# A change to a kernel

A Trainium2 kernel in Tile for eight cores. Each change is traced through the code before it is run; then its result is given, and at the end why.

## The inputs

From the reference program:

~~~python
kernel_name = 'mk_xattn_seq_d2_seqx_r8_20038a'
~~~

The reference program's inputs, by name, type and shape, before any split over the cores:

~~~text
x: bfloat16 [64, 64, 256]
ctx_2048: bfloat16 [64, 64, 256]
L0_xattn_Wg: bfloat16 [32, 64]
L0_xattn_bg: bfloat16 [32]
L0_xattn_Wtheta: bfloat16 [32, 64]
L0_xattn_btheta: bfloat16 [32]
L0_xattn_Wphi: bfloat16 [32, 64]
L0_xattn_bphi: bfloat16 [32]
L0_xattn_Wz: bfloat16 [64, 32]
L0_xattn_bz: bfloat16 [64]
L0_xattn_gamma: bfloat16 [64]
L0_xattn_beta: bfloat16 [64]
L1_xattn_ln1_w: bfloat16 [256]
L1_xattn_ln1_b: bfloat16 [256]
L1_xattn_ln2_w: bfloat16 [256]
L1_xattn_ln2_b: bfloat16 [256]
L1_xattn_maa_x: bfloat16 [256]
L1_xattn_maa_w1: bfloat16 [256, 160]
L1_xattn_maa_w2: bfloat16 [5, 32, 256]
L1_xattn_maa_stack: bfloat16 [5, 256]
L1_xattn_time_decay: bfloat16 [256]
L1_xattn_decay_w1: bfloat16 [256, 64]
L1_xattn_decay_w2: bfloat16 [64, 256]
L1_xattn_faaaa: bfloat16 [32, 8]
L1_xattn_Wr: bfloat16 [256, 256]
L1_xattn_Wk: bfloat16 [256, 256]
L1_xattn_Wv: bfloat16 [256, 256]
L1_xattn_Wg: bfloat16 [256, 256]
L1_xattn_Wo: bfloat16 [256, 256]
L1_xattn_gn_w: bfloat16 [256]
L1_xattn_gn_b: bfloat16 [256]
L1_xattn_ffn_maa_k: bfloat16 [256]
L1_xattn_ffn_maa_r: bfloat16 [256]
L1_xattn_ffn_Wk: bfloat16 [256, 256]
L1_xattn_ffn_Wr: bfloat16 [256, 256]
L1_xattn_ffn_Wv: bfloat16 [256, 256]
~~~

## The kernel

This version passes the check below.

~~~python
import ml_dtypes
import numpy as np
import concourse.bass as bass
from concourse import mybir
from concourse.kernels.custom_comms.operand import get_peer_info
from concourse.libnrt import PhysicalAddress, logical_to_physical_core_id
ALU = mybir.AluOpType
AF = mybir.ActivationFunctionType
AX = mybir.AxisListType
BF = mybir.dt.bfloat16
F32 = mybir.dt.float32
B, C, CI, E = 8, 64, 32, 256
EPS = 1e-5
GROUPS = [list(range(8))]
def input_shard_spec():
    ranks = ("core_a", "core_b", "hbm")
    return {"x": (ranks, None, None), "ctx_2048": (ranks, None, None)}
def _constants():
    p = np.arange(128)
    ident = np.eye(128)
    blk = (p[:, None] // 8 == p[None, :] // 8).astype(np.float64)
    cols = {}
    parts = []
    at = 0
    def put(name, a):
        nonlocal at
        cols[name] = (at, at + a.shape[1])
        parts.append(a)
        at += a.shape[1]
    put("ident", ident)
    put("ones", np.ones((128, 128)))
    put("mean", np.full((128, 128), 1 / 256))
    put("ctr", ident - 1 / 256)
    put("nmean", np.full((128, 128), -1 / 256))
    put("blk", blk)
    put("blkm", blk / 8)
    put("c8", ident - blk / 8)
    for d in range(8):
        put(f"ce{d}", blk * ((p[None, :] % 8 == d) - 1 / 8))
    return np.concatenate(parts, 1).astype(ml_dtypes.bfloat16), cols
def kernel(tc, ins, outs):
    nc = tc.nc
    V, S, G, T = nc.vector, nc.scalar, nc.gpsimd, nc.tensor
    mm = T.matmul
    table, cols = _constants()
    ctab = nc.inline_tensor(table, name="ctab")
    L0 = lambda n: ins["L0_xattn_" + n]
    L1 = lambda n: ins["L1_xattn_" + n]
    with tc.sbuf_pool(name="w", bufs=1) as wp:
        qbc = lambda ap: ap.rearrange("p q (b c) -> p q b c", b=B)
        def ps(shape, dtype=F32):
            return pp.tile(shape, dtype, name="mm")
        def sb(name, shape, dtype=BF):
            return wp.tile(shape, dtype, name=name)
        w0 = tc.sbuf_pool(name="w0", bufs=1)
        t0 = tc.sbuf_pool(name="t0", bufs=2)
        w0p, tp = w0.__enter__(), t0.__enter__()
        def sb0(name, shape, dtype=BF):
            return w0p.tile(shape, dtype, name=name)
        xa = sb0("xa", [128, 4, E])
        ca = sb0("ca", [128, 4, E])
        wph = sb0("wph", [32, 2, 64])
        wth = sb0("wth", [32, 2, 64])
        wg0 = sb0("wg0", [32, 2, 64])
        bph = sb0("bph", [32, 1])
        wz = sb0("wz", [64, 32])
        con = sb("con", [128, table.shape[1]])
        K = lambda n: con[:, cols[n][0] : cols[n][1]]
        dup = lambda ap: ap.unsqueeze(1).to_broadcast([32, 2, 64])
        nc.sync.dma_start(out=wph[:], in_=dup(L0("Wphi")[:, :]))
        nc.scalar.dma_start(out=wth[:], in_=dup(L0("Wtheta")[:, :]))
        nc.sync.dma_start(out=ca[:], in_=ins["ctx_2048"].rearrange("b c e -> (b c) e").rearrange("(g p) e -> p g e", p=128))
        nc.scalar.dma_start(out=con[:, 0:256], in_=ctab[:, 0:256])
        nc.sync.dma_start(out=xa[:], in_=ins["x"].rearrange("b c e -> (b c) e").rearrange("(g p) e -> p g e", p=128))
        nc.scalar.dma_start(out=bph[:], in_=L0("bphi").rearrange("(a b) -> a b", b=1))
        nc.sync.dma_start(out=wz[:], in_=L0("Wz")[:, :])
        nc.scalar.dma_start(out=wg0[:], in_=dup(L0("Wg")[:, :]))
        wraw = {}
        for i, n in enumerate(("Wv", "Wk", "Wr", "Wg", "Wo", "ffn_Wk", "ffn_Wr", "ffn_Wv")):
            wraw[n] = sb("r_" + n, [128, 2, E])
            nc.sync.dma_start(out=wraw[n][:], in_=L1(n).rearrange("(k p) e -> p k e", p=128))
        amat = sb0("amat", [128, 2, 64])
        gmat = sb0("gmat", [128, 2, 64])
        gz = sb0("gz", [128, 4, 2, 2, 66])
        V.memset(amat[:], 0.0)
        V.memset(gmat[:], 0.0)
        G.memset(gz[:, :, :, :, 64:65], 1.0)
        S.preload_act_table_set("exp_and_others")
        vr = sb("vr", [32, E])
        names = ["ln1_w", "ln1_b", "ln2_w", "ln2_b", "maa_x", "time_decay", "gn_w", "gn_b", "ffn_maa_k", "ffn_maa_r"]
        row = {n: i for i, n in enumerate(names)}
        for n, i in row.items():
            G.dma_start(out=vr[i : i + 1, :], in_=L1(n).rearrange("(a e) -> a e", a=1))
        row["u"] = 10
        G.dma_start(out=vr[10:11, :], in_=L1("faaaa").rearrange("h s -> (h s)").rearrange("(a e) -> a e", a=1))
        row["stack"] = 11
        G.dma_start(out=vr[11:16, :], in_=L1("maa_stack")[:, :])
        for j in range(2):
            G.dma_start(out=vr[16 + 8 * j : 24 + 8 * j, :], in_=ins["ctx_2048"][:, j, :])
        gb = sb("gb", [128, 2, 64])
        G.dma_start(out=gb[:, 0], in_=L0("gamma").rearrange("(a e) -> a e", a=1).to_broadcast([128, 64]))
        G.dma_start(out=gb[:, 1], in_=L0("beta").rearrange("(a e) -> a e", a=1).to_broadcast([128, 64]))
        s0 = sb("s0", [128, 2, B, 8])
        for h in range(2):
            G.dma_start(
                out=s0[:, h],
                in_=ins["ctx_2048"]
                .rearrange("b c e -> b (c e)")[:, 512 + 1024 * h : 1536 + 1024 * h]
                .rearrange("b (p d) -> p b d", d=8),
            )
        w1 = sb("w1", [128, 2, 384])
        V.memset(w1[:].bitcast(F32), 0.0)
        w2 = sb("w2", [128, 3, E])
        V.memset(w2[:].bitcast(F32), 0.0)
        oneb = sb("oneb", [128, 1], F32)
        V.memset(oneb[:], 0.0)
        for half in range(2):
            V.memset(oneb[64 * half + 32 : 64 * half + 33], 30.0)
        for h in range(2):
            nc.sync.dma_start(
                out=w1[:, h, 0:320].rearrange("p (i k) -> p i k", k=64)[:, :, 0:32],
                in_=L1("maa_w1")[128 * h : 128 * h + 128, :].rearrange("p (i k) -> p i k", k=32),
            )
        for half in range(2):
            n = 3 - half
            nc.sync.dma_start(
                out=w2[64 * half : 64 * half + 32, 0:n, :],
                in_=L1("maa_w2")[half::2].rearrange("i k e -> k i e"),
            )
            nc.sync.dma_start(
                out=w2[64 * half + 32 : 64 * half + 33, 0:n, :], in_=L1("maa_stack")[half::2].unsqueeze(0),
            )
        dw1 = sb("dw1", [128, 2, 64])
        nc.sync.dma_start(out=dw1[:], in_=L1("decay_w1").rearrange("(h p) o -> p h o", h=2))
        dw2 = sb("dw2", [65, E])
        nc.sync.dma_start(out=dw2[64:65, :], in_=L1("time_decay").rearrange("(a e) -> a e", a=1))
        nc.sync.dma_start(out=dw2[0:64, :], in_=L1("decay_w2")[:, :])
        nc.sync.dma_start(out=con[:, 256:], in_=ctab[:, 256:])
        pp0 = tc.psum_pool(name="ps0", bufs=3)
        pq0 = pp0.__enter__()
        p0 = lambda tag, shape, bufs, dtype=F32: pq0.tile(shape, dtype, name=tag, bufs=bufs)
        idle = sb0("idle", [128, 512])
        V.memset(idle[:], 0.0)
        pwarm = p0("t", [128, 512], 2)
        for i in range(10):
            mm(pwarm[:], lhsT=idle[:, 0:128], rhs=idle[:], start=True, stop=True)
        pa = p0("f", [128, 66], 4)
        mm(pa[:, 0:64], lhsT=wph[:].rearrange("k a b -> k (a b)"), rhs=wth[:, 0], start=True, stop=True)
        mm(pa[:, 64:65], lhsT=wth[:].rearrange("k a b -> k (a b)"), rhs=bph[:], start=True, stop=True)
        for j in range(2):
            V.tensor_copy(amat[64 * j : 64 * j + 64, j], pa[64 * j : 64 * j + 64, 0:64])
        qb = sb("qb", [128, 1], F32)
        V.tensor_copy(qb[:], pa[:, 64:65])
        pz = p0("f", [32, 64], 4, BF)
        T.transpose(pz[:], wz[:], K("ident")[0:64, 0:64])
        wzt = sb0("wzt", [32, 64])
        V.tensor_copy(wzt[:], pz[:])
        pm = p0("f", [128, 64], 4)
        mm(pm[:], lhsT=wg0[:].rearrange("k a b -> k (a b)"), rhs=wzt[:].rearrange("k (c q) -> k q c", q=4), start=True, stop=True)
        for j in range(2):
            V.tensor_copy(gmat[64 * j : 64 * j + 64, j], pm[64 * j : 64 * j + 64, :])
        qts = [sb0(f"qt{i}", [128, 2, E]) for i in range(2)]
        for i in range(2):
            pq = p0("f", [128, 2, E], 4)
            mm(pq[:], lhsT=amat[:].rearrange("k a b -> k (a b)"), rhs=ca[:, 2 * i : 2 * i + 2, :], start=True, stop=True)
            S.activation(qts[i][:], pq[:], AF.Identity, bias=qb[:])
        def mix(n, w, i):
            width = w.shape[2]
            cur, prv = sb(f"mc_{n}", [128, 2, width]), sb(f"mp_{n}", [128, 2, width])
            for h in range(2):
                G.tensor_scalar(cur[:, h, 0:width], w[:, h], der[:, i, h : h + 1], None, ALU.mult)
                G.tensor_scalar(prv[:, h, 0:width], w[:, h], col(n, h), None, ALU.mult)
            mixed[n] = (cur, prv)
        wys = sb("wys", [128, 2, 2, 4, 2, 4, 16])
        pstat = p0("stat", [1, 256], 1)
        pairs = B // 2
        pfs, ets = {}, {}
        def scores(g):
            pf = [p0("f", [128, 2, E], 4) for _ in range(2)]
            for h in range(2):
                for bb in range(2):
                    hp = slice(64 * bb, 64 * bb + 64)
                    mm(pf[bb][:, h], lhsT=qts[g // 2][hp, g % 2, h * 128 : h * 128 + 128], rhs=xa[hp, g, :], start=True, stop=True)
                    pfs[g, bb] = pf[bb]
        def top(g, bb):
            nm = tp.tile([128, 2], F32, name="nm", bufs=4)
            V.tensor_reduce(nm[:], pfs[g, bb][:], AX.X, ALU.max, negate=True)
            return nm
        def expo(g, bb, nm):
            et = tp.tile([128, 2, E], BF, name="et", bufs=4)
            for h in range(2):
                S.activation(et[:, h], pfs[g, bb][:, h], AF.Exp, bias=nm[:, h : h + 1])
            ets[g, bb] = et
        def values(g):
            pg = p0("t", [128, 2, 2, 128], 2)
            for gg in range(2):
                for jh in range(2):
                    mm(pg[:, gg, jh], lhsT=xa[:, g + gg, jh * 128 : jh * 128 + 128],
                       rhs=gmat[:].rearrange("k a b -> k (a b)"), start=True, stop=True)
            S.copy(gz[:, g : g + 2].rearrange("p g j b l -> p (g j) b l")[:, :, :, 0:64],
                   pg[:].rearrange("p g j (b l) -> p (g j) b l", b=2))
        def turned(g, bb):
            pt = p0("t", [128, 2, E], 2, BF)
            for jh in range(2):
                for ih in range(2):
                    T.transpose(pt[:, jh, ih * 128 : ih * 128 + 128], ets[g, bb][:, ih, jh * 128 : jh * 128 + 128], K("ident"))
            return pt
        def stats(g):
            pair = wys[:, g // 2].rearrange("p s q h b c -> p s q h (b c)")[:, :, :, :, 32 * (g % 2) : 32 * (g % 2) + 32]
            for h in range(2):
                mm(pstat[:], lhsT=K("ones")[:, 0:1], rhs=pair[:, :, :, h].rearrange("p s q n -> p (s q) n"),
                   start=g + h == 0, stop=g + h == 4)
        scores(0)
        nms = [top(0, bb) for bb in range(2)]
        values(0)
        for bb in range(2):
            expo(0, bb, nms[bb])
        scores(1)
        mixed = {}
        for g in range(pairs):
            nxt = g + 1 < pairs
            if g == 1:
                values(2)
            etts = []
            for bb in range(2):
                pt = turned(g, bb)
                if nxt:
                    nm = top(g + 1, bb)
                ett = tp.tile([128, 2, E], BF, name="ett", bufs=3)
                V.tensor_copy(ett[:], pt[:])
                etts.append(ett)
                if nxt:
                    expo(g + 1, bb, nm)
            pw = p0("w", [128, 2, 2, 65], 1)
            for bb in range(2):
                for ih in range(2):
                    for jh in range(2):
                        mm(pw[:, bb, ih, :], lhsT=etts[bb][:, jh, ih * 128 : ih * 128 + 128], rhs=gz[:, g, jh, bb, 0:65],
                           start=jh == 0, stop=jh == 1)
            if g + 2 < pairs:
                scores(g + 2)
            rc = tp.tile([128, 2, 2, 1], F32, name="rc")
            V.reciprocal(rc[:], pw[:, :, :, 64:65])
            for bb in range(2):
                V.tensor_tensor(
                    wys[:, g // 2, 0, :, :, 2 * (g % 2) + bb, :],
                    pw[:, bb, :, 0:64].rearrange("p h (q c) -> p q h c", q=4),
                    rc[:, bb].unsqueeze(1).to_broadcast([128, 4, 2, 16]), ALU.mult,
                )
            pair = wys[:, g // 2].rearrange("p s q h b c -> p s q h (b c)")[:, :, :, :, 32 * (g % 2) : 32 * (g % 2) + 32]
            S.activation(pair[:, 1], pair[:, 0], AF.Square)
            if g:
                stats(g - 1)
            if g == 1:
                vec = sb("vec", [128, 2, 32], F32)
                vst = sb("vst", [128, 2, 2, B])
                for h in range(2):
                    pv = p0("t", [128, 32], 2, BF)
                    T.transpose(pv[:], vr[:, h * 128 : h * 128 + 128], K("ident")[0:32, 0:32])
                    S.copy(vec[:, h], pv[:])
                    S.copy(vst[:, h].rearrange("p j b -> p (j b)"), pv[:, 16:32])
                col = lambda n, h, i=0: vec[:, h, row[n] + i : row[n] + i + 1]
                der = sb("der", [128, 5, 2], F32)
                for i, n in enumerate(("maa_x", "ffn_maa_k", "ffn_maa_r")):
                    G.tensor_scalar(der[:, i], vec[:, :, row[n]], -1.0, 1.0, ALU.mult, ALU.add)
                for i, n in enumerate(("gn_w", "gn_b")):
                    G.tensor_scalar(der[:, 3 + i], vec[:, :, row[n]], 0.5, None, ALU.mult)
                mix("maa_x", w1, 0)
                lnb = sb("lnb", [128, 2, 2])
                for i, n in enumerate(("ln2_b", "ln1_b")):
                    G.tensor_copy(lnb[:, i], vec[:, :, row[n]])
                    for h in range(2):
                        G.tensor_scalar(vst[:, h, i], vst[:, h, i], col(n, h), None, ALU.subtract)
                lnb2 = lnb[:, 0]
                b1x = sb("b1x", [128, 4, 2, 64])
                G.tensor_copy(b1x[:], lnb[:, 1].unsqueeze(1).unsqueeze(3).to_broadcast([128, 4, 2, 64]))
                blku = sb("blku", [128, 2, 128])
                for h in range(2):
                    G.tensor_scalar(blku[:, h], K("blk"), col("u", h), None, ALU.mult)
        stats(pairs - 1)
        epst = sb("epst", [128, 1], F32)
        G.memset(epst[:], EPS)
        onef = sb("onef", [8, 128], F32)
        G.memset(onef[:], 1.0 / (64 * 256))
        stat = sb("stat", [1, 8, 16], F32)
        V.tensor_reduce(stat[:], pstat[:].rearrange("p (m b c) -> p m c b", b=2, c=16), AX.X, ALU.add)
        every = sb("every", [8, 128], F32)
        spare = sb("spare", [1, 4], F32)
        S.activation(spare[:, 0:1], stat[:, 0, 0:1], AF.Abs_reciprocal_sqrt, bias=epst[0:1])
        with tc.collective(replica_groups=GROUPS, shared_outs=[every[:]], sems=1) as cc:
            (recv,) = cc.sems
            inc = cc.remote_dma_broadcast_einops(every[:], stat[:].rearrange("p m c -> p (m c)"), remote_sem=recv, repeat="R p f -> S (R p) f")
            cc.wait_inc(recv, inc, acquire=[every[:]])
        pp0.__exit__(None, None, None)
        psl = tc.psum_pool(name="ps", bufs=6)
        pp = psl.__enter__()
        wt = {}
        def turn(n, eng, scale=None):
            wt[n] = sb("t_" + n, [128, 2, E])
            pw = ps([128, 2, E], BF)
            for h in range(2):
                for k in range(2):
                    T.transpose(pw[:, h, k * 128 : k * 128 + 128], wraw[n][:, k, h * 128 : h * 128 + 128], K("ident"))
            if scale is not None:
                S.activation(wt[n][:], pw[:], AF.Copy, scale=scale)
            else:
                (V.tensor_copy if eng is V else S.copy)(wt[n][:], pw[:])
        xt = sb("xt", [128, 2, 4, 2, 64])
        for g in range(2):
            px = ps([128, 2, 256], BF)
            for h in range(2):
                for i in range(2):
                    T.transpose(px[:, h, i * 128 : i * 128 + 128], xa[:, 2 * g + i, h * 128 : h * 128 + 128], K("ident"))
            S.copy(xt[:, g], px[:].rearrange("p h (n q) -> p q h n", q=4))
        pcs = [pp.tile([128, 2, 256], F32, name="patt", bufs=2) for _ in range(2)]
        def centre(g, src, first):
            for h in range(2):
                mm(pcs[g][:, h], lhsT=K("ctr"), rhs=src[:, :, h], start=first and h == 0, stop=False)
                mm(pcs[g][:, h], lhsT=K("nmean"), rhs=src[:, :, 1 - h], start=False, stop=not first and h == 1)
        perm = lambda ap: ap.rearrange("p (c q) -> p q c", q=4)
        gexp = sb("gexp", [128, 4, 8, 16])
        G.tensor_copy(gexp[:], perm(gb[:, 0]).unsqueeze(2).to_broadcast([128, 4, 8, 16]))
        wyg = sb("wyg", [128, 2, 512])
        for n in ("Wv", "Wk"):
            turn(n, V)
        for g in range(2):
            V.tensor_tensor(wyg[:, g], wys[:, g, 0].rearrange("p q h b c -> p (q h b c)"),
                            gexp[:].rearrange("p q a c -> p (q a c)"), ALU.mult)
        for n in ("Wr", "Wg"):
            turn(n, V)
        pst = ps([128, 2, 64])
        mm(pst[:].rearrange("p s l -> p (s l)"), lhsT=onef[:], rhs=every[:], start=True, stop=True)
        pb = ps([128, 3])
        for o in range(3):
            for h in range(2):
                mm(pb[:, o : o + 1], lhsT=w1[:, h, 128 * o : 128 * o + 128], rhs=lnb[:, 1, h : h + 1], start=h == 0, stop=h == 1)
        for g in range(2):
            centre(g, xt[:, g], True)
        thb = sb("thb", [128, 3], F32)
        V.tensor_tensor(thb[:], pb[:], oneb[:].to_broadcast([128, 3]), ALU.add)
        mean, msq, var = (sb(f"bn{i}", [128, 64], F32) for i in range(3))
        v4 = lambda ap: ap.rearrange("p (q c) -> p q c", q=4)
        S.activation(msq[:], pst[:, 0], AF.Square)
        V.tensor_tensor(var[:], pst[:, 1], msq[:], ALU.subtract)
        rse = sb("rse", [128, 4, 8, 16])
        S.activation(rse[:], v4(var[:]).unsqueeze(2).to_broadcast([128, 4, 8, 16]), AF.Abs_reciprocal_sqrt, bias=epst[:])
        sh = sb("sh", [128, 3, 4, 16])
        S.copy(sh[:, 0], v4(pst[:, 0]))
        G.tensor_tensor(sh[:, 1], sh[:, 0], perm(gb[:, 0]), ALU.mult)
        G.tensor_tensor(sh[:, 2], sh[:, 1], rse[:, :, 0], ALU.mult)
        G.tensor_tensor(sh[:, 1], perm(gb[:, 1]), sh[:, 2], ALU.subtract)
        t0.__exit__(None, None, None)
        w0.__exit__(None, None, None)
        tpl = tc.sbuf_pool(name="t", bufs=1)
        tp = tpl.__enter__()
        vdram = nc.dram_tensor("vdram", [2, 128, 512], BF)
        fl = lambda ap: ap.rearrange("p q h n -> p (q h n)")
        tds, w4s = [], []
        for g in range(2):
            w4 = sb(f"w4{g}", [128, 4, 8, 16], F32)
            G.memset(w4[:, :, :, 0:1], 0.0)
            w4s.append(w4)
            td = sb(f"td{g}", [65, 4, 64])
            G.memset(td[64:65], 1.0)
            tds.append(td)
        fins = [sb(f"fin{g}", [128, 2, E]) for g in range(2)]
        def late_weights():
            turn("ffn_Wk", S)
            turn("ffn_Wr", S)
            for i, n in ((1, "k"), (2, "r")):
                cur, prv = sb(f"mc_{n}", [128, 2, E]), sb(f"mp_{n}", [128, 2, E])
                w, name = wt["ffn_W" + n], "ffn_maa_" + n
                for h in range(2):
                    S.activation(cur[:, h], w[:, h], AF.Copy, scale=der[:, i, h : h + 1])
                    S.activation(prv[:, h], w[:, h], AF.Copy, scale=col(name, h))
                mixed[name] = (cur, prv)
            turn("Wo", S)
            turn("ffn_Wv", S, 0.5)
            pw = ps([128, 2, E])
            for h in range(2):
                for o in range(2):
                    for k in range(2):
                        mm(pw[:, h, o * 128 : o * 128 + 128], lhsT=wraw["Wo"][:, k, h * 128 : h * 128 + 128],
                           rhs=K("ctr" if k == o else "nmean"), start=k == 0, stop=k == 1)
            S.copy(woc[:], pw[:])
            pb = ps([128, 2])
            for h in range(2):
                for k in range(2):
                    mm(pb[:, h : h + 1], lhsT=wt["ffn_Wk"][:, k, h * 128 : h * 128 + 128], rhs=lnb2[:, k : k + 1], start=k == 0, stop=k == 1)
            S.copy(kb[:], pb[:])
        kb = sb("kb", [128, 2], F32)
        woc = sb("woc", [128, 2, E])
        LOOP = ("ad", "sd", "rsd")
        def one(g):
            def t(name, shape, dtype=BF):
                return tp.tile(shape, dtype, name=f"{name}_{g}", bufs=2 if name in LOOP else 1)
            def rstd(parts, w, n):
                pvar = ps([128, n])
                for i, sq in enumerate(parts):
                    mm(pvar[:], lhsT=w, rhs=sq, start=i == 0, stop=i == len(parts) - 1)
                rs = t("rs", [128, n])
                S.activation(rs[:], pvar[:], AF.Abs_reciprocal_sqrt, bias=epst[:])
                return rs
            zs = t("zs", [128, 4, 2, 64])
            V.tensor_tensor(fl(zs[:]), wyg[:, g], rse[:].rearrange("p q a c -> p (q a c)"), ALU.mult)
            pc = pcs[g]
            centre(g, zs, False)
            yield
            sq = t("sq", [128, 2, 256])
            S.activation(sq[:], pc[:], AF.Square)
            us = t("un", [128, 2, 256])
            for h in range(2):
                V.tensor_scalar(us[:, h], pc[:, h], col("ln1_w", h), None, ALU.mult)
            rs = rstd([sq[:, 0], sq[:, 1]], K("mean"), 256)
            zc = t("zc", [128, 2, 256])
            S.copy(zc[:], pc[:])
            xp = t("xp", [128, 5, 2, 64])
            V.tensor_tensor(
                xp[:, 1:5].rearrange("p q h n -> p h q n"), us[:].rearrange("p h (q n) -> p h q n", q=4),
                rs[:].rearrange("p (q n) -> p q n", q=4).unsqueeze(1).to_broadcast([128, 2, 4, 64]), ALU.mult,
            )
            blocks = xp[:].rearrange("p q h (b c) -> p q (h b) c", b=4)
            V.tensor_copy(
                xp[:, 0].rearrange("p h (b c) -> p h b c", b=4)[:, :, :, 0:1],
                vst[:, :, 1, 4 * g : 4 * g + 4].unsqueeze(3),
            )
            V.tensor_copy(blocks[:, 0, :, 1:16], blocks[:, 4, :, 0:15])
            cur, prv = xp[:, 1:5], xp[:, 0:4]
            sx = t("sx", [128, 4, 2, 64])
            V.tensor_tensor(fl(sx[:]), fl(prv), fl(cur), ALU.subtract)
            xn = t("xn", [128, 4, 2, 64])
            G.tensor_tensor(fl(xn[:]), fl(cur), fl(b1x[:]), ALU.add)
            z = t("z", [128, 2, 4, 64])
            G.tensor_tensor(
                zs[:].rearrange("p q h (b c) -> p q (h b) c", b=4), zs[:].rearrange("p q h (b c) -> p q (h b) c", b=4),
                sh[:, 1].unsqueeze(2).to_broadcast([128, 4, 8, 16]), ALU.add,
            )
            G.tensor_tensor(z[:].rearrange("p h q n -> p q h n"), zs[:], xt[:, g], ALU.add)
            zf = lambda h: z[:, h].rearrange("p q n -> p (q n)")
            if g == 1:
                S.activation(spare[:, 2:3], rs[0:1, 0:1], AF.Exp)
            yield
            wc, wpv = mixed["maa_x"]
            th = t("th", [128, 3, 256])
            for a, b in ((1, 3), (0, 1)):
                pth = ps([128, b - a, 256])
                for o in range(a, b):
                    oo = slice(128 * o, 128 * o + 128)
                    for h in range(2):
                        mm(pth[:, o - a], lhsT=wc[:, h, oo], rhs=cur[:, :, h], start=h == 0, stop=False)
                    for h in range(2):
                        mm(pth[:, o - a], lhsT=wpv[:, h, oo], rhs=prv[:, :, h], start=False, stop=h == 1)
                for o in range(a, b):
                    S.activation(th[:, o], pth[:, o - a], AF.Tanh, bias=thb[:, o : o + 1])
            def mixed_inputs(which):
                pys = []
                for i, *_ in which:
                    py = ps([128, 4, 2, 64])
                    strip = slice(64 * (i % 2), 64 * (i % 2) + 64)
                    for h in range(2):
                        mm(py[:, :, h], lhsT=w2[strip, i // 2, h * 128 : h * 128 + 128], rhs=th[strip, i // 2], start=True, stop=True)
                    pys.append(py)
                out = []
                for (i, via, eng), py in zip(which, pys):
                    y = t(f"y{i}", [128, 4, 2, 64])
                    if via is S:
                        S.copy(y[:], py[:])
                        V.tensor_tensor(fl(y[:]), fl(y[:]), fl(sx[:]), ALU.mult)
                    else:
                        V.tensor_tensor(fl(y[:]), fl(py[:]), fl(sx[:]), ALU.mult)
                    if eng is None:
                        out.append(y)
                        continue
                    x5 = t(f"x5{i}", [128, 4, 2, 64])
                    eng.tensor_tensor(fl(x5[:]), fl(y[:]), fl(xn[:]), ALU.add)
                    out.append(x5)
                return out
            def project(x5, n):
                po = ps([128, 4, 2, 64])
                for h in range(2):
                    for k in range(2):
                        mm(po[:, :, h], lhsT=wt[n][:, k, h * 128 : h * 128 + 128], rhs=x5[:, :, k], start=k == 0, stop=k == 1)
                return po
            yield
            x5v, yw = mixed_inputs(((2, V, V), (1, S, None)))
            yield
            vt = t("vt", [128, 4, 2, 64])
            S.copy(vt[:], project(x5v, "Wv")[:])
            nc.scalar.dma_start(out=vdram[g], in_=fl(vt[:]))
            vrep = t("vrep", [128, 8, 512])
            src = vdram[g].rearrange("(h d) t -> h d t", d=8)
            for i in range(2):
                nc.sync.dma_start(
                    out=vrep[:, 4 * i : 4 * i + 4],
                    in_=src[:, 4 * i : 4 * i + 4].unsqueeze(1).to_broadcast([16, 8, 4, 512]),
                )
            pd = ps([64, 4, 64])
            for i, q in enumerate((3, 0, 2, 1)):
                for x in (xn, yw):
                    for k in range(2):
                        mm(pd[:, i], lhsT=dw1[:, k, :], rhs=x[:, q, k], start=x is xn and k == 0, stop=x is yw and k == 1)
            td = tds[g]
            S.activation(td[0:64].rearrange("p q n -> p (q n)"), pd[:].rearrange("p q n -> p (q n)"), AF.Tanh)
            x5k, x5r = mixed_inputs(((0, S, V), (3, S, G)))
            yield
            pe = ps([128, 4, 2, 64])
            for h in range(2):
                mm(pe[:, :, h], lhsT=dw2[:, h * 128 : h * 128 + 128], rhs=td[:], start=True, stop=True)
            ex = t("ex", [128, 10, 128])
            S.activation(
                ex[:, 2:10].rearrange("p (a b) n -> p a b n", a=2)[:, :, 0:2],
                pe[:].rearrange("p (a b) h n -> p a b (h n)", a=2), AF.Exp,
            )
            kt_ = t("kt", [128, 4, 2, 64])
            S.copy(kt_[:], project(x5k, "Wk")[:])
            V.tensor_tensor(ex[:, 1:5:3], ex[:, 2:4], ex[:, 6:8], ALU.add)
            V.tensor_tensor(ex[:, 8], ex[:, 6], ex[:, 7], ALU.add)
            V.tensor_tensor(ex[:, 0:6:5], ex[:, 2:4], ex[:, 8].unsqueeze(1).to_broadcast([128, 2, 128]), ALU.add)
            e4 = t("e4", [128, 8, 16])
            V.tensor_tensor(e4[:].rearrange("p a c -> p (a c)"), ex[:, 1], ex[:, 4], ALU.add)
            dc = t("dc", [128, 9, 128])
            S.activation(dc[:, 0:3], ex[:, 0:3], AF.Exp, scale=-1.0)
            w4 = w4s[g]
            S.activation(w4[:, :, :, 1:16], e4[:, :, 0:15].unsqueeze(1).to_broadcast([128, 4, 8, 15]), AF.Exp, scale=-1.0)
            S.activation(dc[:, 3:9], ex[:, 3:9], AF.Exp, scale=-1.0)
            q128 = lambda x: x[:].rearrange("p q h n -> p q (h n)")
            kv, vv = q128(kt_), q128(vt)
            kd = t("kd", [128, 4, 128])
            G.tensor_copy(kd[:, 3], kv[:, 3])
            V.tensor_tensor(kd[:, 0:3], kv[:, 0:3], dc[:, 0:3], ALU.mult)
            kdf = kd[:].rearrange("p q n -> p (q n)")
            def outer(i):
                ad = t("ad", [128, 4, 4, 128])
                for j in range(2):
                    V.tensor_tensor(
                        ad[:, 2 * j : 2 * j + 2].rearrange("p d q n -> p d (q n)"), vrep[:, 4 * i + 2 * j : 4 * i + 2 * j + 2],
                        kdf.unsqueeze(1).to_broadcast([128, 2, 512]), ALU.mult,
                    )
                pu = ps([128, 4, 8, 16])
                for q in range(4):
                    mm(pu[:, :, :, 1:16], lhsT=K("ident"),
                       rhs=ad[:, :, q].rearrange("p d (a c) -> p d a c", c=16)[:, :, :, 0:15], start=q == 0, stop=q == 3)
                mm(pu[:, :, :, 0].rearrange("p d (h b) -> p d h b", h=2), lhsT=K("ident"),
                   rhs=s0[:, :, 4 * g : 4 * g + 4, 4 * i : 4 * i + 4].rearrange("p h b d -> p d h b"), start=True, stop=True)
                return pu
            def scan(pu):
                sd = t("sd", [128, 4, 128])
                V.tensor_tensor_scan(
                    sd[:].rearrange("p d n -> p (d n)"), w4[:].rearrange("p d a c -> p (d a c)"),
                    pu[:].rearrange("p d a c -> p (d a c)"), 0.0, ALU.mult, ALU.add,
                )
                return sd
            yield
            rt_ = t("rt", [128, 4, 2, 64])
            S.copy(rt_[:], project(x5r, "Wr")[:])
            rv = q128(rt_)
            (x5g,) = mixed_inputs(((4, S, G),))
            yield
            pu0 = outer(0)
            yield
            rd = t("rd", [128, 4, 128])
            G.tensor_copy(rd[:, 0], rv[:, 0])
            V.tensor_tensor(rd[:, 1:4], rv[:, 1:4], dc[:, 3:6], ALU.mult)
            lag = [t(f"lag{l}", [128, 4 - l, 128]) for l in range(4)]
            V.tensor_tensor(lag[0][:], rv, kv, ALU.mult)
            V.tensor_tensor(lag[1][:], rv[:, 1:4], kv[:, 0:3], ALU.mult)
            G.tensor_tensor(lag[2][:], rv[:, 2:4], kv[:, 0:2], ALU.mult)
            for i in range(2):
                G.tensor_tensor(lag[2][:, i], lag[2][:, i], dc[:, 7 - i], ALU.mult)
            G.tensor_tensor(lag[3][:, 0], rv[:, 3], kv[:, 0], ALU.mult)
            G.tensor_tensor(lag[3][:, 0], lag[3][:, 0], dc[:, 8], ALU.mult)
            sds = [scan(pu0)]
            yield
            po = project(x5g, "Wg")
            tg = t("tg", [128, 4, 2, 64])
            S.activation(tg[:], po[:], AF.Tanh, scale=0.5)
            gs = t("gs", [128, 4, 2, 64])
            V.scalar_tensor_tensor(fl(gs[:]), fl(tg[:]), 1.0, fl(po[:]), ALU.add, ALU.mult)
            gw, gbt = t("y4", [128, 4, 2, 64]), t("gbt", [128, 2, 4, 64])
            pu1 = outer(1)
            if g == 1:
                S.activation(spare[:, 1:2], tg[0:1, 0, 0, 0:1], AF.Abs_reciprocal_sqrt, bias=epst[0:1])
            yield
            patt = pp.tile([128, 4, 128], F32, name="patt", bufs=2)
            for l in range(4):
                pl = ps([128, 4 - l, 128])
                if l:
                    mm(pl[:], lhsT=K("blk"), rhs=lag[l][:], start=True, stop=True)
                else:
                    for h in range(2):
                        hs = slice(64 * h, 64 * h + 64)
                        mm(pl[:, :, hs], lhsT=blku[:, h], rhs=lag[0][:, :, hs], start=True, stop=True)
                lv = t(f"lv{l}", [128, 4 - l, 128])
                if l < 2:
                    S.copy(lv[:], pl[:])
                    V.tensor_tensor(lv[:], lv[:], vv[:, 0 : 4 - l], ALU.mult)
                else:
                    V.tensor_tensor(lv[:], pl[:], vv[:, 0 : 4 - l], ALU.mult)
                mm(patt[:, l:4], lhsT=K("c8"), rhs=lv[:], start=l == 0, stop=False)
            sds.append(scan(pu1))
            yield
            for i in range(2):
                sd = sds[i]
                r2 = t("rsd", [128, 2, 4, 128])
                V.tensor_tensor(r2[:], rd[:].unsqueeze(1).to_broadcast([128, 2, 4, 128]),
                                sd[:, 0:2].unsqueeze(2).to_broadcast([128, 2, 4, 128]), ALU.mult)
                rest = []
                for j, eng in ((2, G), (3, V)):
                    r1 = t(f"rs{j}", [128, 4, 128])
                    eng.tensor_tensor(r1[:], rd[:], sd[:, j].unsqueeze(1).to_broadcast([128, 4, 128]), ALU.mult)
                    rest.append(r1)
                for j, rhs in ((0, r2[:, 0]), (1, r2[:, 1]), (3, rest[1][:]), (2, rest[0][:])):
                    mm(patt[:], lhsT=K(f"ce{4 * i + j}"), rhs=rhs, start=False, stop=i == 1 and j == 2)
                if i == 0:
                    yield
            for h in range(2):
                S.activation(gw[:, :, h], gs[:, :, h], AF.Copy, scale=der[:, 3, h : h + 1])
                S.activation(gbt[:, h], gs[:, :, h], AF.Copy, scale=der[:, 4, h : h + 1])
            yield
            pa2 = patt[:].rearrange("p q n -> p (q n)")
            sq = t("sq", [128, 2, 256])
            ga, ag = t("y3", [128, 4, 2, 64]), t("ag", [128, 2, 4, 64])
            halves = [slice(256 * i, 256 * i + 256) for i in range(2)]
            for c in halves:
                S.activation(sq[:, c.start // 256], pa2[:, c], AF.Square)
            V.tensor_tensor(fl(ga[:]), pa2, fl(gw[:]), ALU.mult)
            pvs = []
            for c in halves:
                pv = ps([128, 256])
                mm(pv[:], lhsT=K("blkm"), rhs=sq[:, c.start // 256], start=True, stop=True)
                pvs.append(pv)
            flat = lambda x, k: x[:, k].rearrange("p q n -> p (q n)")
            px = ps([128, 2, 256])
            for h in range(2):
                hs = slice(h * 128, h * 128 + 128)
                mm(px[:, h], lhsT=K("ident"), rhs=zc[:, h], start=h == 0, stop=False)
                for k in range(2):
                    mm(px[:, h], lhsT=woc[:, k, hs], rhs=flat(gbt, k), start=False, stop=False)
            yield
            for i in range(2):
                rs = t(f"rg{i}", [128, 256])
                S.activation(rs[:], pvs[i][:], AF.Abs_reciprocal_sqrt, bias=epst[:])
                V.tensor_tensor(
                    ag[:, :, 2 * i : 2 * i + 2].rearrange("p h q n -> p q h n"), ga[:, 2 * i : 2 * i + 2],
                    rs[:].rearrange("p (q h n) -> p q h n", q=2, h=2), ALU.mult,
                )
            yield
            for h in range(2):
                for k in range(2):
                    mm(px[:, h], lhsT=woc[:, k, h * 128 : h * 128 + 128], rhs=flat(ag, k), start=False, stop=h + k == 2)
            sq = t("sq", [128, 2, 256])
            S.activation(sq[:], px[:], AF.Square)
            us = t("un", [128, 2, 256])
            for h in range(2):
                V.tensor_scalar(us[:, h], px[:, h], col("ln2_w", h), None, ALU.mult)
            pv = ps([128, 256])
            for h in range(2):
                mm(pv[:], lhsT=K("mean"), rhs=sq[:, h], start=h == 0, stop=h == 1)
            tok = lambda ap, j: ap[:, 128 * j : 128 * j + 128]
            agf = t("x53", [128, 4, 2, 64])[:].rearrange("p (a b) h n -> p a b h n", a=2).rearrange("p a b h n -> p a (b h n)").rearrange("p a (q n) -> p a q n", q=4)
            G.tensor_tensor(agf, ag[:], gbt[:], ALU.add)
            as_tok = lambda x: x[:].rearrange("p (j b) h n -> p j (b h n)", j=2)
            p2b = as_tok(t("y0", [128, 4, 2, 64]))
            rs = t("rs", [128, 256])
            S.activation(rs[:], pv[:], AF.Abs_reciprocal_sqrt, bias=epst[:])
            if g == 1:
                S.activation(spare[:, 3:4], rs[0:1, 0:1], AF.Tanh)
            yield
            xp2 = t("xp2", [128, 2, 5, 64])
            xf = xp2[:].rearrange("p h q n -> p h (q n)")
            V.tensor_tensor(xf[:, :, 64:320], us[:], rs[:].unsqueeze(1).to_broadcast([128, 2, 256]), ALU.mult)
            b2 = xp2[:].rearrange("p h q (b c) -> p h q b c", b=4)
            V.tensor_copy(b2[:, :, 0, :, 0:1], vst[:, :, 0, 4 * g : 4 * g + 4].unsqueeze(3))
            V.tensor_copy(b2[:, :, 0, :, 1:16], b2[:, :, 4, :, 0:15])
            cur2 = lambda h: xf[:, h, 64:320]
            prv2 = lambda h: xf[:, h, 0:256]
            yield
            kc, kp = mixed["ffn_maa_k"]
            kk = t("kk", [128, 2, 256])
            for h in range(2):
                pk = ps([128, 256])
                hs = slice(h * 128, h * 128 + 128)
                for k in range(2):
                    mm(pk[:], lhsT=kc[:, k, hs], rhs=cur2(k), start=k == 0, stop=False)
                for k in range(2):
                    mm(pk[:], lhsT=kp[:, k, hs], rhs=prv2(k), start=False, stop=k == 1)
                S.activation(kk[:, h], pk[:], AF.Relu, bias=kb[:, h : h + 1])
                V.tensor_tensor(kk[:, h], kk[:, h], kk[:, h], ALU.mult)
            yield
            p2x = ps([128, 2, E])
            for j in range(2):
                for k in range(2):
                    mm(p2x[:, j, k * 128 : k * 128 + 128], lhsT=tok(zf(k), j), rhs=K("ident"), start=j + k == 0, stop=False)
                for k in range(2):
                    mm(p2x[:, j], lhsT=tok(flat(agf, k), j), rhs=wt["Wo"][:, k, :], start=False, stop=j + k == 2)
            S.copy(p2b, p2x[:])
            rc_, rp_ = mixed["ffn_maa_r"]
            tr = as_tok(t("y1", [128, 4, 2, 64]))
            for j in range(2):
                pr = ps([128, E])
                for k in range(2):
                    mm(pr[:], lhsT=lnb2[:, k : k + 1].to_broadcast([128, 128]), rhs=wt["ffn_Wr"][:, k, :], start=k == 0, stop=False)
                    mm(pr[:], lhsT=tok(cur2(k), j), rhs=rc_[:, k, :], start=False, stop=False)
                    mm(pr[:], lhsT=tok(prv2(k), j), rhs=rp_[:, k, :], start=False, stop=k == 1)
                S.activation(tr[:, j], pr[:], AF.Tanh, scale=0.5)
            yield
            fin = fins[g]
            uu = as_tok(t("y2", [128, 4, 2, 64]))
            for j in range(2):
                pf = ps([128, E])
                for k in range(2):
                    mm(pf[:], lhsT=tok(kk[:, k], j), rhs=wt["ffn_Wv"][:, k, :], start=k == 0, stop=k == 1)
                V.scalar_tensor_tensor(uu[:, j], tr[:, j], 1.0, pf[:], ALU.add, ALU.mult)
                V.tensor_tensor(fin[:, j], uu[:, j], p2b[:, j], ALU.add)
        runs = [one(0), one(1)]
        order = [0, 1, 0, 1] + [0] * 2 + [0, 1] * 16 + [1] * 2
        for at, g in enumerate(order):
            next(runs[g], None)
            if at == 22:
                late_weights()
        allf = [tp.tile([128, 8, 2 * E], BF, name=f"allf{g}") for g in range(2)]
        orow = outs[0].rearrange("b l e -> (b l) e").rearrange("(r g n t q) e -> g q t n r e", r=8, g=2, t=2, q=2)
        with tc.collective(replica_groups=GROUPS, shared_outs=[a[:] for a in allf], sems=2) as cc:
            for arm in tc.SwitchCoreId([mybir.EngineType.Pool, mybir.EngineType.SP], n=128):
                rank = arm.logical % 8
                first = arm.logical - rank
                peers = [PhysicalAddress.from_phys(logical_to_physical_core_id(first + r)) for r in range(8)]
                to = get_peer_info(arm.pa, peers[0])
                total = sum(get_peer_info(p, peers[0]).peer_dma_mask.bit_count() for p in peers)
                for g in range(2):
                    cc.remote_dma(
                        allf[g][:, rank], fins[g][:].rearrange("p t e -> p (t e)"), remote_sem=cc.sems[g],
                        pid=to.peer_pid, routing_id=to.peer_routing_id, dma_engine_mask=to.peer_dma_mask,
                    )
                if rank == 0:
                    for g in range(2):
                        cc.wait_inc(cc.sems[g], total, acquire=[allf[g][:]])
                        for q in range(2):
                            for i in range(2):
                                nc.sync.dma_start(
                                    out=orow[g, q, i], in_=allf[g][64 * q : 64 * q + 64, :, i * E : i * E + E],
                                )
        psl.__exit__(None, None, None)
        tpl.__exit__(None, None, None)
~~~

## The check

Each version is built for the chip and then run in the instruction-level simulator with its race detector on. The run must end, and the outputs must be finite and agree with the reference within bounds. A version can fail by a data race, a semaphore race, a deadlock, NaN or inf, wrong values, a read of memory that it has not written, or a refusal by the build. The simulator fills memory that was never written with NaN and refuses most reads of bytes that still belong to an earlier tile. Tile gives a tile its slot at its first write; tiles of one tag take their slots in the order in which the code first writes them, while other ready work may be reordered; a deadlock over slots is found when the kernel is built.

## Change 1, to the kernel above

~~~diff
--- before.py
+++ after.py
@@ -713,10 +713,10 @@
                 V.scalar_tensor_tensor(uu[:, j], tr[:, j], 1.0, pf[:], ALU.add, ALU.mult)
                 V.tensor_tensor(fin[:, j], uu[:, j], p2b[:, j], ALU.add)
         runs = [one(0), one(1)]
-        order = [0, 1, 0, 1] + [0] * 2 + [0, 1] * 16 + [1] * 2
+        order = [0, 1, 0, 1] + [0] * 4 + [0, 1] * 14 + [1] * 4
         for at, g in enumerate(order):
             next(runs[g], None)
-            if at == 22:
+            if at == 16:
                 late_weights()
         allf = [tp.tile([128, 8, 2 * E], BF, name=f"allf{g}") for g in range(2)]
         orow = outs[0].rearrange("b l e -> (b l) e").rearrange("(r g n t q) e -> g q t n r e", r=8, g=2, t=2, q=2)
~~~

### Trace

1. The diff has one hunk. `order` changes from `[0,1,0,1] + [0]*2 + [0,1]*16 + [1]*2` to `[0,1,0,1] + [0]*4 + [0,1]*14 + [1]*4`. The call of `late_weights()` moves from after index 22 to after index 16. The touched resources are the interleaving of the two generators, the PSUM tags `mm` (6 banks) and `patt` (2 banks), and the moment at which `woc`, `kb`, `wt[...]` and `mixed[...]` are filled. No shape or pool size changes.

2. Does each generator still finish? The yields in `one(g)` come after `centre`, `z`, `th`, `x5v`, `x5k/x5r`, the definition of `scan`, `x5g`, `pu0`, `scan(pu0)`, `pu1`, `scan(pu1)`, the `i == 0` products, `gw/gbt`, the first part of `px`, `ag`, `rs`, `xp2`, `kk` and `tr`. That is 19 yields and 20 segments. The new list gives g=0 2+4+14 = 20 calls and g=1 2+14+4 = 20. Both `fins` are written before the collective.

3. Positions: indices 0 to 7 run g0 segments 1 to 6 and g1 segments 1 to 2. For k = 0..13, index 8+2k runs g0 segment 7+k and index 9+2k runs g1 segment 3+k. Indices 36 to 39 run g1 segments 17 to 20. The lag grows from 2 segments to 4.

4. Are the late weights written before use? Index 16 is k=4, g0 segment 11. The first reader is `lhsT=woc[:, k, hs]` in segment 14, reached by g0 at index 22. `mixed["ffn_maa_k"]` and `kb` are read in segment 18, and `wt["Wo"]` and `mixed["ffn_maa_r"]` in segment 19. All come after index 16, so neither a Python KeyError nor an unwritten read arises.

5. Are the inputs of `late_weights` ready at index 16? `wraw` is filled by DMA near the start. `der`, `col` and `lnb` come from the g==1 block of the attention loop. `kb` and `woc` are named before the loop runs. `mixed["maa_x"]` is not replaced. Its `sb` names (`mc_k`, `mp_k`, `t_Wo` and others) are each used once, so no slot is shared.

6. Can tag `mm` run out of its 6 banks? Tiles crossing a yield are `pu0` (8 to 9), `pu1` (10 to 11), two `pvs` (14 to 15) and `px` (14 to 16). At index 16 g0 has just scanned `pu1`, and g1 stands after segment 6 with `pe` and the `Wk` projection read. No `mm` tile is held, so `late_weights` takes its tiles one after another, each with its reader before the next.

7. First trips: index 10 leaves g0 `pu0`. Index 11 is g1 segment 4, whose `mixed_inputs` opens two tiles: three held. Index 14 leaves g0 `pu1`, and index 15 is g1 segment 6, whose tiles are consumed one by one.

8. Middle trip: g1 segment 8 at index 19 opens `pu0`, and segment 9 at 21 scans it. Index 22 opens g0's `px` and two `pvs`: three. Index 23 is g1 segment 10, opening `po` and `pu1`: five, under six. Index 24 reads both `pvs`. At 25 `px`, `pu1` and one of the sequential `pl` tiles are live, so pressure falls.

9. Last trips: g1 segment 14 is index 31 and holds three. Index 32 is g0 segment 19 with `p2x` and then two `pr`, each read before the next opens: at most six even if all three overlapped. Indices 36 to 39 run g1 alone.

10. Tag `patt`: the order is `pcs[0]`, `pcs[1]`, `patt` of g0 (index 16), `patt` of g1 (index 25). The last reads of `pcs[0]` and `pcs[1]` are in segment 2, indices 2 and 3. No reader of an old tile depends on a newer one.

11. Could accumulation groups disturb each other? `px` stays open from index 22 to 26, `patt` of g0 from 16 to 20. The Trainium skill's PSUM page says `first_mm` clears bits only in its own 2 KiB bank and written quadrants. Live tiles sit in different banks, so the foreign matmuls between do not clear theirs.

12. SBUF tags in `one` carry `_{g}`, and the sequence inside each g is untouched. Reuses such as `y4`, `x53`, `rs`, `sq` and `sd` therefore see the same order as before. `vdram[g]` and `tds[g]` are per g. `spare` is written inside `one` only when g == 1, in separate columns. No operand changes, so engine legality is unaffected; different activation interleaving costs table loads, and the numbers of each g stay the same.

13. Weighing: no fault was found. The riskiest new access is g1's `po` and `pu1` beside g0's `px` and `pvs` at index 23, closed by `bufs=6` against five live tiles. The next is `woc` in segment 14, closed by index 16 preceding 22. The forecast is a pass.

Verdict before the run: it passes the check (chance of passing: 93 in 100).

### Result

The version passed the check.

## Why change 1 passed

A near version read memory that it had not written, or went out of bounds:

~~~text
concourse.bass_interp.WorkerFailure: Worker process crashed during simulation: 1 (exit code 1), 2 (exit code 1), 3 (exit code 1), 4 (exit code 1), 5 (exit code 1), 6 (exit code 1), 7 (exit code 1), 8 (exit code 1)
Worker 1 raised RuntimeError: Attempt to read data for sbuf tensor woc_567 (id: 99) accessed memory that's uninitialized
(The other workers' errors are in this exception's `raised`, and on stderr.)
~~~

From that version to this one:

~~~diff
--- before.py
+++ after.py
@@ -717,5 +717,5 @@
         for at, g in enumerate(order):
             next(runs[g], None)
-            if at == 24:
+            if at == 16:
                 late_weights()
         allf = [tp.tile([128, 8, 2 * E], BF, name=f"allf{g}") for g in range(2)]
~~~

`woc` is allocated by `woc = sb("woc", [128, 2, E])` but filled only by `S.copy(woc[:], pw[:])` inside `late_weights()`. Its first reader is `lhsT=woc[:, k, hs], rhs=flat(gbt, k)`, in the fourteenth of the generator's twenty segments. The rule comes from the code: the call runs after `next(runs[g], None)` of its index, so that index must be lower than the one at which g0 reaches segment 14.

The original order puts g0's segment 14 at index 24, and `at == 22` is early enough. The new order starts g0 four segments ahead of g1. Index 8+2k runs g0's segment 7+k, so segment 14 falls at index 22. With `if at == 16:` the call follows g0's segment 11, and `woc` is written three g0 segments before its reader. `kb`, `wt["Wo"]` and the two `ffn` entries of `mixed` are read later still, from segment 18 at index 30 on.

The near version differs only in `if at == 24:`. There the matmuls on `woc` are issued at index 22, before any write, and the message names exactly that tensor: `woc_567` "accessed memory that's uninitialized". By the same count, keeping `at == 22` would also be too late, since g0's segment 14 runs before that call; not run.

On a chip. No chip run of this version is shown, and a pass in the simulator leaves that open.

The trace in hindsight. The forecast was right. Step 4 decided it: segment 14 at index 22 against the call after index 16, and the near version's message on `woc` confirms which reader comes first. The segment map of steps 2 and 3 recounts to 19 yields and 20 calls for each generator. The bank counts also recount: five tiles of tag `mm` at index 23 and at most six at index 32, against `bufs=6`. The pass settles for the build and the simulator that no slot deadlock arises, and that `px` and `patt`, open across foreign matmuls, keep their sums.

To carry over. When the interleaving of generators is changed, recount at which index each one reaches the first reader of anything filled by a call tied to a fixed index. That call must run at an earlier index than the reader, and the tiles held across yields must be recounted against `bufs`.
